# A change to a kernel

A Trainium2 kernel in raw Bass. Each change is traced through the code before it is run; then its result is given, and at the end why.

## The inputs

From the reference program:

~~~python
kernel_name = 'mk_flamingo_gated_d1_seqx_r8_4a3878'
~~~

The reference program's inputs, by name, type and shape:

~~~text
x: float32 [16, 128, 128]
ctx_1024: float32 [16, 128, 128]
g_xattn: float32 [1]
g_ffn: float32 [1]
L0_xattn_Wq: float32 [128, 128]
L0_xattn_bq: float32 [128]
L0_xattn_Wk: float32 [128, 128]
L0_xattn_bk: float32 [128]
L0_xattn_Wv: float32 [128, 128]
L0_xattn_bv: float32 [128]
L0_xattn_Wo: float32 [128, 128]
L0_xattn_bo: float32 [128]
L0_ffn_gate_w: float32 [128, 8]
L0_ffn_gate_b: float32 [8]
L0_ffn_w1: float32 [8, 128, 512]
L0_ffn_b1: float32 [8, 512]
L0_ffn_w2: float32 [8, 512, 128]
L0_ffn_b2: float32 [8, 128]
~~~

## The kernel

This version passes the check below. Parts that the changes do not touch are left out, as marked.

~~~python
import numpy as np
import concourse.bass as bass
from concourse import mybir
from contextlib import ExitStack
SEQS, QLEN, D = 16, 128, 128
HEADS, HD = 16, 8
EXPERTS, HID = 8, 512
TOKENS = SEQS * QLEN
P = 128
CHUNK = 4
CT = CHUNK * QLEN
CHUNKS = SEQS // CHUNK
PAIRS = HEADS // 2
TERMS = 6
SLOTS = 8
HALVES = 2
ROWS = 64
MAX_SLOT, MAX_STEP = 6, 32
PARTS, RESTS = 4, 3
DX = D + EXPERTS
GROUPS = ((0, 8), (8, 16))
ACT_BLOCKS = 2
NPART = 3
VW = HD + 1
VZ = 2 * VW
HC = HID // P
CAP = TOKENS + P
TILES = TOKENS // P + EXPERTS - 1
RW = DX + 1
WROW = HID + HC * D + HC
WARM = 10
EPS = 1e-5
KEY_PACK = (("wk", D), ("bk", 1))
FIRST_PACK = (("wq", D), ("bq", 1), ("ident", P), ("bv", 1))
LATE_PACK = (("wo", D), ("wo_gate", EXPERTS), ("gate_w", EXPERTS), ("wo_turned", D), ("bo_col", 1), ("one_col", 1), ("eights", EXPERTS), ("region", EXPERTS), ("upto", EXPERTS * EXPERTS),
             ("tiles_no", TILES), ("token_no", SEQS), ("b2f", D), ("my_expert", 1), ("spare", RW))
VALUE_PACK = (("wv", D),)
HALF_PACK = (("identb", P), ("before", P), ("regionb", EXPERTS))
ROW_PACK = (("bo", D), ("bo_gate", EXPERTS), ("gate_b", EXPERTS), ("gates", 2))
TERM_PARTS = {"q": (0, 1, 2, 0, 1, 0), "k": (0, 0, 0, 1, 1, 2)}
def build(nc, io):
    fp32, bf16 = mybir.dt.float32, mybir.dt.bfloat16
    i32, u32 = mybir.dt.int32, mybir.dt.uint32
    ALU, ACT, AX = mybir.AluOpType, mybir.ActivationFunctionType, mybir.AxisListType
    ds = bass.ds
    rows_dram = nc.dram_tensor("rows_dram", [EXPERTS * CAP + P, RW], fp32, kind="Internal").ap()
    with ExitStack() as ctx:
        def sb(name, shape, dt=fp32):
            return ctx.enter_context(nc.sbuf_tensor(name, shape, dt))
        def sem(name):
            return ctx.enter_context(nc.semaphore(name))
# ... lines 52 to 54 left out
        def field(pack, fields, name):
            at = 0
            for n, w in fields:
                if n == name:
                    return packs[pack][:, at:at + w]
                at += w
# ... lines 61 to 68 left out
        identb, before, regionb = (field("half", HALF_PACK, n) for n, _ in HALF_PACK)
# ... lines 70 to 72 left out
        gate_sum = sb("gate_sum", [P, EXPERTS])
        onesb = sb("onesb", [P, P], bf16)
        x_wide = sb("x", [P, SEQS, DX])
        x, x_gate = x_wide[:, :, 0:D], x_wide[:, :, D:DX]
        routed = sb("routed", [P, SEQS, RW])
        x1 = routed[:, :, 0:D]
        row_scale, row_offset = routed[:, :, D], routed[:, :, D + 1]
        wexp = sb("wexp", [P, EXPERTS, WROW])
        xn = wexp[:, :, :].rearrange("p e w -> p (e w)")[:, 0:SEQS * D].rearrange("p (t d) -> p t d", d=D)
        x1_wide, x1_gate = routed[:, :, 0:DX], routed[:, :, D:DX]
        ctxT = sb("ctxT", [P, TOKENS])
        stats = sb("stats", [P, SEQS, 6])
# ... lines 85 to 90 left out
        std = sb("std", [P, SEQS])
        rest = {n: [sb(f"{n}_rest{u}", [P, CT]) for u in range(RESTS)] for n in "kq"}
        part = {n: [sb(f"{n}_part{u}", [P, NPART, CT], bf16) for u in range(PARTS)] for n in "kq"}
        stack = {n: sb(f"{n}_stack", [P, CHUNKS, PAIRS, CT], bf16) for n in "qk"}
        qst, kst = stack["q"], stack["k"]
        vall = sb("vall", [P, SEQS, PAIRS, 2 * VZ])
# ... lines 97 to 120 left out
        R = 6
        spaces = {"qst": qst[:, :, :, :].rearrange("p c g t -> p (c g t)").bitcast(fp32), "ctxT": ctxT[:, :]}
        used = {"qst": 0, "ctxT": 0}
        def take(n, place="qst"):
            used[place] += n
            assert used[place] <= spaces[place].shape[-1]
            return spaces[place][:, used[place] - n:used[place]]
# ... lines 128 to 138 left out
        first_pair, second_pair, shifted_pair = (ctx.enter_context(nc.psum_tensor(f"pair{i}", [P, 2 * CT], fp32))
                                                 for i in range(3))
        act_bank, dve_bank = (ctx.enter_context(nc.psum_tensor(f"bank{i}", [P, CT], fp32)) for i in (6, 7))
        score_pair = (first_pair, second_pair)
        bank = [pair[:, k * CT:(k + 1) * CT] for pair in (first_pair, second_pair, shifted_pair) for k in range(2)]
        bank += [act_bank[:, :], dve_bank[:, :]]
        pv_out = act_bank[:, 0:HALVES * P].rearrange("p (t q) -> p t q", t=HALVES)
        heads_turned = act_bank[:, 256:384]
# ... lines 147 to 153 left out
        s_wv = sem("value_weights_loaded")
        s_xin = [sem(f"x_{c}_loaded") for c in range(CHUNKS)]
        s_cin = [sem(f"ctx_{c}_loaded") for c in range(CHUNKS)]
        s_gates = sem("gates_ready")
        s_clear = sem("stack_chunks_cleared")
        s_minus = [sem(f"minus_one_rows_{c}_loaded") for c in range(CHUNKS)]
        s_ones = sem("ones_ready")
        s_spare = sem("spare_stored")
        s_rstd = sem("rstd_ready")
        s_shift1 = sem("row_shift_ready")
        s_std = sem("deviation_ready")
        s_veps = sem("variance_plus_eps_ready")
        s_key = sem("key_weights_loaded")
        s_first = sem("first_weights_loaded")
        s_row = sem("row_vectors_loaded")
        s_xb = sem("x_plus_bias_ready")
        s_pool = sem("pool_own_order")
        s_xn = {e: sem(f"xn_ready_by_{e}") for e in ("act", "dve")}
        s_xt = sem("xn_transposed")
        s_xtc = sem("xnT_ready")
        s_proj = {n: sem(f"{n}_projected") for n in "kq"}
        s_high = {n: sem(f"{n}_high_part_ready") for n in "kq"}
        s_rest = {n: sem(f"{n}_rest_ready") for n in "kq"}
        s_mid = {n: sem(f"{n}_middle_part_ready") for n in "kq"}
        s_low = {n: sem(f"{n}_low_part_ready") for n in "kq"}
        s_stack = {n: [sem(f"{n}_stack_{c}_filled") for c in range(CHUNKS)] for n in "kq"}
        s_v = sem("v_projected")
        s_vc = sem("v_ready")
        s_chain = sem("dve_own_order")
        s_s1 = sem("score_halves_ready")
        s_mx = sem("maxima_halves_taken")
        s_nm = sem("max_split")
        s_mt = sem("max_transposed")
        s_mtc = sem("max_copied")
        s_mrow = [sem("max_rows_even"), sem("max_rows_odd")]
        s_s2 = sem("shifted_halves_ready")
        s_exp = sem("probs_halves_ready")
        s_pv = sem("pv_done")
        s_ot = sem("pv_evacuated")
        s_ott = sem("pv_transposed")
        s_norm = sem("heads_normalised")
        s_ht = sem("heads_transposed")
        s_htc = sem("headsT_ready")
        s_wo = sem("output_projected")
        s_x1 = sem("x1_ready")
        s_rs = sem("sums_inverted")
        s_xgate = sem("x_gate_products_ready")
        s_xgatec = sem("x_gate_products_taken")
        s_logit = sem("gate_logits_ready")
        s_weight = sem("row_weights_ready")
        s_shift = sem("gate_logits_shifted")
        s_gexp = sem("gate_exp_ready")
        s_oh = sem("choice_ready")
        s_rank = sem("ranks_ready")
        s_routed = sem("routed_rows_ready")
        s_scat = sem("routed_rows_scattered")
        s_tab = sem("tile_table_ready")
        s_padrow = sem("pad_rows_ready")
        s_pad = sem("pads_stored")
        s_tile = [sem(f"tile_loaded_{u}") for u in range(R)]
        s_wexp = sem("expert_weights_loaded")
        s_w1 = sem("w1_in_place")
        s_b2 = sem("b2_split")
        s_scaled = sem("rows_scaled")
        s_tt = sem("rows_transposed")
        s_ttc = sem("rowsT_ready")
        s_up = sem("hidden_ready")
        s_ra = sem("relu_by_act")
        s_rv = sem("relu_by_dve")
        s_down = sem("expert_out_ready")
        s_res = sem("result_ready")
        s_out = [sem(f"result_stored_{u}") for u in range(R)]
        class Order:
            def __init__(self, eng, s):
                self.eng, self.sem, self.n, self.base = eng, s, 0, 0
            def after(self, ins):
                self.n += 1
                ins.then_inc(self.sem, 1)
                self.eng.wait_ge(self.sem, self.base + self.n)
            def loop(self, i, length, since):
                self.base, self.n = since + i * length, 0
        def wait(eng, s, value):
            if not (isinstance(value, int) and value <= 0):
                eng.wait_ge(s, value)
        class Item:
            def __init__(self, n, lag, ring, i=None):
                if i is None:
                    self.no = n - lag
                    self.u, self.lap, self.no2 = self.no % ring, self.no // ring, self.no % 2
                else:
                    k = n - lag
                    self.no, self.u, self.lap, self.no2 = ring * i + k, k % ring, i + k // ring, k % 2
        def pipeline(eng, items, first, ring, one_step, more=None):
            def straight(n):
                one_step(lambda lag: Item(n, lag, ring) if 0 <= n - lag < items else None)
            for n in range(first):
                straight(n)
            with eng.Fori(0, (items - first) // ring) as i:
                for k in range(ring):
                    one_step(lambda lag: Item(first + k, lag, ring, i))
            for n in range(items, items + first):
                straight(n)
                if more:
                    more(n - items)
        LAG_MT, LAG_S2, LAG_PV, LAG_HT, LAG_OUT = 1, 3, 4, 5, 6
        LAG_TURN, LAG_UP, LAG_DOWN = 1, 2, 3
        RANK_BANKS = (None, 0)
        EXPERTS_FIRST = 11
        assert (TILES - EXPERTS_FIRST) % R == 0 and EXPERTS_FIRST >= LAG_DOWN + R - 1
        def attention(one_step):
            for n in range(SEQS + LAG_OUT):
                one_step(n, lambda lag: n - lag if 0 <= n - lag < SEQS else None)
        LAST = CHUNKS - 1
        STATS_STEP = {10: 0, 14: 1, 18: 2}
        RANK_STEP = 17
        def chunk(c):
            return slice(c * CHUNK, (c + 1) * CHUNK)
        def experts(eng, one_step):
            pipeline(eng, TILES, EXPERTS_FIRST, R, one_step)
        def experts_straight(one_step):
            for n in range(TILES + LAG_DOWN):
                one_step(lambda lag: Item(n, lag, R) if 0 <= n - lag < TILES else None)
        def tok(u):
            return slice(u * QLEN, (u + 1) * QLEN)
        ALL_STACK = 16 * TERMS
        def seq_of(n):
            return n // CHUNK, tok(n % CHUNK)
        def pads(eng, parity):
            for e in range(parity, EXPERTS, 2):
                first = eng.value_load(pad_rows[0:1, e:e + 1], min_val=0, max_val=EXPERTS * CAP)
                eng.dma_start(rows_dram[ds(first, P), :], spare).then_inc(s_pad, 16)
        def wide(a, at):
            return a[:, at].unsqueeze(2).to_broadcast([P, at.stop - at.start, EXPERTS])
        def every(a, at):
            return a.unsqueeze(1).to_broadcast([P, at.stop - at.start, EXPERTS])
        def group_ranks(g):
            first, end = GROUPS[g]
            width = end - first + (end == SEQS)
            out = dve_bank[:, 392:] if g == 0 else bank[RANK_BANKS[g]]
            return out[:, 0:width * EXPERTS].rearrange("p (t e) -> p t e", e=EXPERTS)
        block = ctx.enter_context(nc.Block())
        @block.sync
        def _(sp):
            def load_x(c):
                sp.dma_start(x[:, chunk(c), :], io["x"][:, chunk(c), :]).then_inc(s_xin[c], 16)
            def load_ctx(c):
                sp.dma_start(ctxT[:, c * CT:(c + 1) * CT], io["ctxT"][:, c * CT:(c + 1) * CT]).then_inc(s_cin[c], 16)
            def minus_rows(c):
                sp.wait_ge(s_clear, 2 * c + 1)
                sp.dma_start(kst[MAX_SLOT:P:MAX_STEP, c].rearrange("r g t -> r (g t)"),
                             io["minus_ones"].to_broadcast([P // MAX_STEP, PAIRS * CT])).then_inc(s_minus[c], 16)
            def fill(n, c, k):
                sp.wait_ge(s_clear, 2 * c + 1 + (n == "q"))
                if k == 0:
                    sp.wait_ge(s_high[n], c + 1)
                elif k == 1 and c == 0:
                    sp.wait_ge(s_mid[n], 1)
                else:
                    sp.wait_ge(s_low[n], c + 1)
                for s in range(TERMS):
                    if TERM_PARTS[n][s] == k:
                        sp.dma_start(stack[n][s:P:SLOTS, c], part[n][c % PARTS][:, k, :]).then_inc(s_stack[n][c], 16)
            load_x(0)
            sp.wait_ge(s_cin[0], 16)
            load_x(1)
            load_ctx(1)
            load_x(2)
            load_ctx(2)
            minus_rows(0)
            fill("k", 0, 0)
            load_x(3)
            load_ctx(3)
            fill("k", 0, 1)
            fill("k", 0, 2)
            for k in range(NPART):
                fill("q", 0, k)
            minus_rows(1)
            fill("k", 1, 0)
            fill("q", 1, 0)
            for m in range(SEQS):
                c, t = seq_of(m)
                sp.wait_ge(s_mtc, m + 1)
                sp.dma_start(qst[MAX_SLOT:P:MAX_STEP, c, :, t], nmaxT[m % 2][:, :]).then_inc(s_mrow[m % 2], 16)
                if m < 2:
                    fill("kq"[m], 1, 1)
                    fill("kq"[m], 1, 2)
                elif m < 2 + 4 * (CHUNKS - 2):
                    c, step = 2 + (m - 2) // 4, (m - 2) % 4
                    if step == 0:
                        minus_rows(c)
                    if step % 2 == 0:
                        fill("kq"[step // 2], c, 0)
                    else:
                        fill("kq"[step // 2], c, 1)
                        fill("kq"[step // 2], c, 2)
                if m >= SEQS - EXPERTS:
                    e = m - (SEQS - EXPERTS)
                    sp.dma_start(wexp[:, e, :], io["wexp"][e * P:(e + 1) * P, :]).then_inc(s_wexp, 16)
            sp.wait_ge(s_padrow, 1)
            pads(sp, 0)
            sp.wait_ge(s_pad, 16 * EXPERTS)
            sp.wait_ge(s_spare, 16)
            sp.wait_ge(s_scat, 16 * SEQS)
            sp.wait_ge(s_tab, 1)
            def load_tile(item):
                if t := item(0):
                    first = sp.value_load(tab[0:1, ds(t.no + TILES, 1)], min_val=0, max_val=EXPERTS * CAP)
                    wait(sp, s_res, t.no - R + 1)
                    sp.dma_start(rows[t.u], rows_dram[ds(first, P), :]).then_inc(s_tile[t.u], 16)
            experts(sp, load_tile)
        @block.gpsimd
        def _(pool):
            order = Order(pool, s_pool)
            G = nc.gpsimd
            order.after(G.memset(power[:, :], -0.5))
            def clear(n, c):
                G.memset(stack[n][:, c].rearrange("p g t -> p (g t)").bitcast(u32), 0).then_inc(s_clear, 1)
            clear("k", 0)
            clear("q", 0)
            clear("k", 1)
            for c in range(CHUNKS):
                pool.wait_ge(s_veps, c + 1)
                order.after(G.tensor_tensor(rstd[:, chunk(c)], veps[:, chunk(c)], power[:, chunk(c)], ALU.pow))
                G.tensor_tensor(shift[:, chunk(c)], nmean[:, chunk(c)], rstd[:, chunk(c)], ALU.mult).then_inc(s_shift1, 1)
                G.tensor_tensor(std[:, chunk(c)], veps[:, chunk(c)], rstd[:, chunk(c)], ALU.mult).then_inc(s_std, 1)
                if c == 0:
                    clear("q", 1)
                elif c < LAST:
                    clear("kq"[c - 1], 2)
            def lower_parts(n, c):
                u = c % PARTS
                pool.wait_ge(s_rest[n], c + 1)
                order.after(G.tensor_copy(part[n][u][:, 1, :], rest[n][c % RESTS][:, :]))
                G.tensor_tensor(part[n][u][:, 2, :], rest[n][c % RESTS][:, :], part[n][u][:, 1, :], ALU.subtract)\
                 .then_inc(s_low[n], 1)
            def add_bias(c):
                if c == 0:
                    pool.wait_ge(s_gates, 1)
                    pool.wait_ge(s_xn["act"], CHUNKS)
                    pool.wait_ge(s_xn["dve"], CHUNKS)
                pool.wait_ge(s_xgatec, c + 1)
                if c == 0:
                    order.after(G.tensor_tensor(bo_wide, bo_wide, gates[:, 0:1].to_broadcast([P, DX]), ALU.mult))
                G.tensor_tensor(x_wide[:, chunk(c), :], x_wide[:, chunk(c), :], bo_wide.unsqueeze(1).to_broadcast([P, CHUNK, DX]),
                                ALU.add).then_inc(s_xb, 1)
            def invert_std(c):
                pool.wait_ge(s_veps, CHUNKS + c + 1)
                G.tensor_tensor(rstd[:, chunk(c)], veps[:, chunk(c)], power[:, chunk(c)], ALU.pow).then_inc(s_rstd, 1)
                pool.wait_ge(s_rstd, c + 1)
            def gate_logits(c):
                at = chunk(c)
                invert_std(c)
                order.after(G.tensor_tensor(mean_step[:, at], nmean[:, at], mv[:, at, 0], ALU.add))
                order.after(G.tensor_tensor(logit[:, at, :], wide(mean_step, at), every(gate_sum[:, :], at), ALU.mult))
                order.after(G.tensor_tensor(logit[:, at, :], x1_gate[:, at, :], logit[:, at, :], ALU.subtract))
                order.after(G.tensor_tensor(logit[:, at, :], logit[:, at, :], wide(rstd, at), ALU.mult))
                G.tensor_tensor(logit[:, at, :], logit[:, at, :], every(gate_b, at), ALU.add).then_inc(s_logit, 1)
            parts3 = [slice(32 * k, 32 * k + EXPERTS) for k in range(NPART)]
            def split_b2():
                order.after(G.tensor_copy(b2p[:, :], b2f))
                order.after(G.tensor_tensor(b2r[:, :], b2f, b2p[:, :], ALU.subtract))
                order.after(G.tensor_copy(b2m[:, :], b2r[:, :]))
                order.after(G.tensor_copy(b2p[parts3[1], :], b2m[parts3[1], :]))
                G.tensor_tensor(b2p[parts3[2], :], b2r[parts3[2], :], b2m[parts3[2], :], ALU.subtract).then_inc(s_b2, 1)
                pool.wait_ge(s_b2, 1)
            def scatter(first, end):
                for t in range(first, end):
                    pool.indirect_dma_start(rows_dram, bass.IndirectOffsetOnAxis(ap=rowpos[:, t:t + 1], axis=0),
                                            routed[:, t, :], None).then_inc(s_scat, 16)
            lower_parts("k", 1)
            lower_parts("q", 1)
            for n in range(SEQS):
                pool.wait_ge(s_mx, HALVES * (n + 1))
                wait(pool, s_mt, n - 1)
                order.after(G.tensor_copy(nmax[n % 2][:, :, 0, :], smax[n % 2][:, :, :]))
                G.tensor_tensor(nmax[n % 2][:, :, 1, :], smax[n % 2][:, :, :], nmax[n % 2][:, :, 0, :], ALU.subtract)\
                 .then_inc(s_nm, 1)
                if n == 0:
                    lower_parts("k", 2)
                elif n == 1:
                    lower_parts("q", 2)
                elif n == 2:
                    clear("k", LAST)
                    add_bias(0)
                elif n == 3:
                    lower_parts("k", 3)
                elif n == 4:
                    lower_parts("q", 3)
                elif n < 8:
                    if n == 5:
                        clear("q", LAST)
                    add_bias(n - 4)
                elif n == 8:
                    pool.wait_ge(s_w, 16)
                    split_b2()
                elif n == 9:
                    pool.dma_start(rows_dram[EXPERTS * CAP:EXPERTS * CAP + P, :], spare).then_inc(s_spare, 16)
                elif n == 11:
                    gate_logits(0)
                elif n == 14:
                    gate_logits(1)
            pool.wait_ge(s_routed, 1)
            pool.wait_ge(s_weight, 1)
            scatter(0, 2)
            invert_std(2)
            scatter(2, 4)
            invert_std(LAST)
            scatter(4, 8)
            pool.wait_ge(s_routed, 2)
            pool.wait_ge(s_weight, 2)
            scatter(8, SEQS)
            for t in range(TILES):
                pool.wait_ge(s_res, t + 1)
                pool.indirect_dma_start(io["out"], bass.IndirectOffsetOnAxis(
                    ap=tokens[t % R][:, :].bitcast(u32), axis=0), result[t % R], None,
                    bounds_check=TOKENS - 1, oob_is_err=False).then_inc(s_out[t % R], 16)
            for u in range(R):
                pool.wait_ge(s_out[u], 16 * len(range(u, TILES, R)))
        @block.scalar
        def _(act):
            act.dma_start(packs["key"][:, :], io["key"]).then_inc(s_key, 16)
            act.dma_start(ctxT[:, 0:CT], io["ctxT"][:, 0:CT]).then_inc(s_cin[0], 16)
            act.dma_start(packs["first"][:, :], io["first"]).then_inc(s_first, 16)
            act.dma_start(packs["value"][:, :], io["value"]).then_inc(s_wv, 16)
            act.dma_start(packs["row"][:, :], io["row"].to_broadcast([P, packs["row"].shape[1]])).then_inc(s_row, 16)
            act.wait_ge(s_ones, 1)
            nc.scalar.activation(warm_act[:, :], onesb[:, 0:1], ACT.Exp)
            act.wait_ge(s_key, 16)
            def high(n, c, bias):
                act.wait_ge(s_proj[n], c + 1)
                nc.scalar.activation(part[n][c % PARTS][:, 0, :], bank[(4 if n == "k" else 6) + c % 2], ACT.Identity, bias=bias)\
                  .then_inc(s_high[n], 1)
            def middle(n):
                act.wait_ge(s_rest[n], 1)
                nc.scalar.activation(part[n][0][:, 1, :], rest[n][0][:, :], ACT.Copy).then_inc(s_mid[n], 1)
            def normalise(c):
                act.wait_ge(s_shift1, c + 1)
                act.wait_ge(s_xin[c], 16)
                for b in range(c * CHUNK, c * CHUNK + ACT_BLOCKS):
                    ins = nc.scalar.activation(xn[:, b, :], x[:, b, :], ACT.Identity, bias=shift[:, b:b + 1],
                                               scale=rstd[:, b:b + 1])
                ins.then_inc(s_xn["act"], 1)
            def turn_out(c):
                act.wait_ge(s_xt, c + 1)
                act.wait_ge(s_v, c + 1)
                nc.scalar.activation(ctxT[:, c * CT:(c + 1) * CT], bank[c % 2], ACT.Copy).then_inc(s_xtc, 1)
            def values(c):
                if c == 0:
                    act.wait_ge(s_ones, 1)
                act.wait_ge(s_v, c + 1)
                for r in range(2):
                    at = r * (VZ + VW)
                    ins = nc.scalar.activation(
                        vall[:, chunk(c), :, at:at + HD].rearrange("p b j d -> p (b j) d"),
                        bank[2 + c % 2].rearrange("p (m r d) -> p m r d", r=2, d=HD)[:, :, r, :], ACT.Copy)
                ins.then_inc(s_vc, 1)
            high("k", 0, bk)
# ... lines 511 to 520 left out
            act.dma_start(packs["late"][:, :], io["late"]).then_inc(s_w, 16)
            for c in range(1, LAST):
                turn_out(c)
                high("k", c + 1, bk)
                values(c)
                high("q", c, bq)
                normalise(c + 1)
            turn_out(LAST)
            values(LAST)
            high("q", LAST, bq)
            act.wait_ge(s_row, 16)
            nc.scalar.activation(gates[:, :], gate_in, ACT.Tanh).then_inc(s_gates, 1)
            act.wait_ge(s_rest["q"], CHUNKS)
            act.wait_ge(s_w, 16)
            nc.scalar.activation(pv_out, spare[:, 0:P].unsqueeze(1).to_broadcast([P, HALVES, P]), ACT.Copy).then_inc(s_vc, 1)
            def one_step(n, item):
                m, s, v, h = item(LAG_MT), item(LAG_S2), item(LAG_PV), item(LAG_HT)
                for t in range(HALVES):
                    if s is not None:
                        if t == 0:
                            wait(act, s_pv, s - 1)
                        act.wait_ge(s_s2, HALVES * s + t + 1)
                        nc.scalar.activation(probs[s % 2][:, t].rearrange("p h g q -> p (h g q)"), shifted_pair[:, :], ACT.Exp,
                                             scale=HD ** -0.5).then_inc(s_exp, 1)
                    if t == 0:
                        if v is not None:
                            act.wait_ge(s_pv, v + 1)
                        if m is not None:
                            act.wait_ge(s_mt, m + 1)
                        if v is not None:
                            nc.scalar.activation(oT[v % 2][:, :, :], pv_out, ACT.Copy).then_inc(s_ot, 1)
                        if m is not None:
                            wait(act, s_mrow[m % 2], 16 * (m // 2))
                            nc.scalar.activation(nmaxT[m % 2][:, :], max_turned, ACT.Copy).then_inc(s_mtc, 1)
                        if n == SEQS:
                            gate_exp(0)
                if h is not None:
                    act.wait_ge(s_ht, h + 1)
                    wait(act, s_wo, h)
                    nc.scalar.activation(headsT[:, :], heads_turned, ACT.Identity, bias=bv).then_inc(s_htc, 1)
            def gate_exp(g):
                first, end = GROUPS[g]
                act.wait_ge(s_shift, g + 1)
                nc.scalar.activation(escore[:, first:end, :], logit[:, first:end, :], ACT.Exp).then_inc(s_gexp, 1)
# ... lines 565 to 568 left out
            def expert_step(item):
# ... lines 570 to 574 left out
                if t := item(LAG_TURN):
                    act.wait_ge(s_tt, t.no + 1)
                    wait(act, s_up, t.no - R + 1)
                    nc.scalar.activation(rowsT[t.u], bank[0][:, 0:P], ACT.Copy).then_inc(s_ttc, 1)
                if k := item(LAG_UP):
                    act.wait_ge(s_up, k.no + 1)
                    wait(act, s_down, k.no - R + 1)
                    for c in range(2):
                        ins = nc.scalar.activation(hidT[k.u][:, c, :], bank[1 + k.no2][:, c * P:(c + 1) * P], ACT.Relu,
                                                   bias=w1cur[k.u][:, HID + c:HID + c + 1])
                    ins.then_inc(s_ra, 1)
            experts(act, expert_step)
        @block.vector
        def _(dve):
            order = Order(dve, s_chain)
            V = nc.vector
            V.memset(onesb[:, :], 1.0).then_inc(s_ones, 1)
            V.memset(chosenb[:, SEQS, :], 0.0)
            V.memset(vall[:, :, :, VW:VZ + VW], 0.0)
            V.memset(vall[:, :, :, VZ + VW + HD:2 * VZ], 1.0)
            V.memset(vall[:, :, :, HD:VW], 1.0).then_inc(s_ones, 1)
            def ln_stats(c, src):
                for b in range(c * CHUNK, (c + 1) * CHUNK):
                    ins = V.bn_stats(stats[:, b, :], src[:, b, :])
                order.after(ins)
                for b in range(c * CHUNK, (c + 1) * CHUNK):
                    ins = V.bn_aggr(mv[:, b, :], stats[:, b, :])
                order.after(ins)
            def first_stats(c):
                dve.wait_ge(s_xin[c], 16)
                ln_stats(c, x)
                V.tensor_scalar(nmean[:, chunk(c)], mv[:, chunk(c), 0], -1.0, None, ALU.mult)
                V.tensor_scalar(veps[:, chunk(c)], mv[:, chunk(c), 1], EPS, None, ALU.add).then_inc(s_veps, 1)
            def second_stats(c):
                dve.wait_ge(s_x1, CHUNK * (c + 1))
                if c < LAST:
                    ln_stats(c, x1)
                else:
                    order.after(V.bn_stats(stats[:, SEQS - 1, :], x1[:, SEQS - 1, :]))
                    for b in range(c * CHUNK, SEQS):
                        ins = V.bn_aggr(mv[:, b, :], stats[:, b, :])
                    order.after(ins)
                V.tensor_scalar(veps[:, chunk(c)], mv[:, chunk(c), 1], EPS, None, ALU.add).then_inc(s_veps, 1)
            def first_rows(c):
                dve.wait_ge(s_shift1, c + 1)
                for b in range(c * CHUNK + ACT_BLOCKS, (c + 1) * CHUNK):
                    ins = V.tensor_scalar(xn[:, b, :], x[:, b, :], mv[:, b, 0:1], rstd[:, b:b + 1], ALU.subtract, ALU.mult)
                ins.then_inc(s_xn["dve"], 1)
            def take_rest(n, c):
                dve.wait_ge(s_high[n], c + 1)
                wait(dve, s_low[n], c - RESTS + 1)
                V.scalar_tensor_tensor(out=rest[n][c % RESTS][:, :], in0=bank[(4 if n == "k" else 6) + c % 2],
                                       scalar=bk if n == "k" else bq, in1=part[n][c % PARTS][:, 0, :],
                                       op0=ALU.add, op1=ALU.subtract).then_inc(s_rest[n], 1)
            def low_part(n):
                dve.wait_ge(s_mid[n], 1)
                V.tensor_tensor(part[n][0][:, 2, :], rest[n][0][:, :], part[n][0][:, 1, :], ALU.subtract).then_inc(s_low[n], 1)
# ... lines 632 to 641 left out
            low_part("q")
            for c in range(2, CHUNKS):
                first_stats(c)
                take_rest("k", c)
                take_rest("q", c - 1)
                first_rows(c)
            take_rest("q", LAST)
            dve.wait_ge(s_w, 16)
            V.tensor_copy(routed[:, :, DX:RW].bitcast(i32).rearrange("p t o -> p (t o)"), token_no)
            dve.wait_ge(s_gates, 1)
            turned = pv_turned.rearrange("p (j w) -> p j w", w=32)[:, :, 0:VZ].rearrange("p j (r d) -> p j r d", r=2)
            def one_step(n, item):
                q, v, o = item(0), item(LAG_PV), item(LAG_OUT)
                if n == SEQS:
                    shift_logits(0)
                    first_choice(0)
                if q is not None:
                    for t in range(HALVES):
                        if t == 0:
                            wait(dve, s_nm, q - 1)
                        dve.wait_ge(s_s1, HALVES * q + t + 1)
                        V.reduce_max(smax[q % 2][:, :, CHUNK * t:CHUNK * (t + 1)],
                                     score_pair[t][:, :].rearrange("p (h g k) -> p h g k", h=2, g=CHUNK), axis=AX.X)\
                         .then_inc(s_mx, 1)
                if o is not None:
                    dve.wait_ge(s_wo, o + 1)
                if v is not None:
                    dve.wait_ge(s_ott, v + 1)
                    V.reciprocal(rsum[:, :, :], turned[:, :, :, HD]).then_inc(s_rs, 1)
                    dve.wait_ge(s_rs, v + 1)
                    wait(dve, s_ht, v)
                    V.tensor_tensor(heads_out[:, :, :, :], turned[:, :, :, 0:HD],
                                    rsum[:, :, :].unsqueeze(3).to_broadcast([P, PAIRS, 2, HD]), ALU.mult).then_inc(s_norm, 1)
                if o is not None:
                    if o % CHUNK == 0:
                        dve.wait_ge(s_xb, o // CHUNK + 1)
                    V.scalar_tensor_tensor(out=x1_wide[:, o, :], in0=projected, scalar=gates[:, 0:1], in1=x_wide[:, o, :],
                                           op0=ALU.mult, op1=ALU.add).then_inc(s_x1, 1)
                if q is not None and q < CHUNKS:
                    gate_products(q)
                if n == RANK_STEP:
                    row_places(0)
                    row_weights(0)
                if n in STATS_STEP:
                    second_stats(STATS_STEP[n])
                if n == SEQS:
                    second_choice(0)
                elif n == SEQS + 4:
                    gate_logits(2)
                if o is not None and LAST * CHUNK <= o < SEQS - 1:
                    dve.wait_ge(s_x1, o + 1)
                    order.after(V.bn_stats(stats[:, o, :], x1[:, o, :]))
            def gate_products(c):
                at = chunk(c)
                dve.wait_ge(s_xgate, c + 1)
                dve.wait_ge(s_std, c + 1)
                if c == 0:
                    V.tensor_copy(wo_gate, gate_consts[:, 0:EXPERTS])
                    V.tensor_copy(gate_sum[:, :], gate_consts[:, EXPERTS:2 * EXPERTS])
                    V.tensor_copy(bo_gate, gate_consts[:, 2 * EXPERTS:3 * EXPERTS])
                V.tensor_tensor(x_gate[:, at, :], x_gate_out.rearrange("p (t e) -> p t e", e=EXPERTS), wide(std, at), ALU.mult)\
                 .then_inc(s_xgatec, 1)
            def gate_logits(c):
                at = chunk(c)
                order.after(V.tensor_tensor(mean_step[:, at], nmean[:, at], mv[:, at, 0], ALU.add))
                order.after(V.tensor_tensor(logit[:, at, :], wide(mean_step, at), every(gate_sum[:, :], at), ALU.mult))
                order.after(V.tensor_tensor(logit[:, at, :], x1_gate[:, at, :], logit[:, at, :], ALU.subtract))
                dve.wait_ge(s_rstd, c + 1)
                order.after(V.tensor_tensor(logit[:, at, :], logit[:, at, :], wide(rstd, at), ALU.mult))
                order.after(V.tensor_tensor(logit[:, at, :], logit[:, at, :], every(gate_b, at), ALU.add))
            def shift_logits(g):
                at = slice(*GROUPS[g])
                if g == 0:
                    dve.wait_ge(s_logit, 2)
                order.after(V.reduce_max(top[:, at], logit[:, at, :], axis=AX.X))
                V.tensor_tensor(logit[:, at, :], logit[:, at, :], wide(top, at), ALU.subtract).then_inc(s_shift, 1)
            def first_choice(g):
                at = slice(*GROUPS[g])
                dve.wait_ge(s_shift, g + 1)
                order.after(V.scalar_tensor_tensor(out=hit[:, at, :], in0=logit[:, at, :], scalar=0.0, in1=every(eights, at),
                                                   op0=ALU.is_equal, op1=ALU.mult))
                order.after(V.reduce_max(first_no[:, at], hit[:, at, :], axis=AX.X))
                order.after(V.tensor_tensor(hit[:, at, :], every(eights, at), wide(first_no, at), ALU.is_equal))
# ... lines 725 to 739 left out
            def row_weights(g):
                at = slice(*GROUPS[g])
                order.after(V.reduce_sum(esum[:, at], escore[:, at, :], axis=AX.X))
                V.tensor_tensor(alone[:, at], final_no[:, at], first_no[:, at], ALU.is_equal)
                order.after(V.reciprocal(esum[:, at], esum[:, at]))
                V.tensor_tensor(second[:, at], second[:, at], esum[:, at], ALU.mult)
                order.after(V.tensor_tensor(alone[:, at], alone[:, at], esum[:, at], ALU.mult))
                order.after(V.tensor_tensor(weight[:, at], alone[:, at], second[:, at], ALU.max))
                order.after(V.tensor_tensor(row_scale[:, at], weight[:, at], rstd[:, at], ALU.mult))
                V.scalar_tensor_tensor(out=row_offset[:, at], in0=mv[:, at, 0], scalar=-1.0, in1=row_scale[:, at],
                                       op0=ALU.mult, op1=ALU.mult).then_inc(s_weight, 1)
            def row_places(g):
                first, end = GROUPS[g]
                at, ranks = slice(first, end), group_ranks(g)
                dve.wait_ge(s_rank, g + 1)
                dve.wait_ge(s_oh, g + 1)
                order.after(V.tensor_tensor(hit[:, at, :], ranks[:, 0:end - first, :], chosenb[:, at, :], ALU.mult))
                order.after(V.reduce_sum(top[:, at], hit[:, at, :], axis=AX.X))
                V.tensor_copy(rowpos[:, at], top[:, at]).then_inc(s_routed, 1)
                if end == SEQS:
                    V.tensor_copy(pad_rows[:, :], ranks[0:1, end - first, :]).then_inc(s_padrow, 1)
                    order.after(V.tensor_tensor(count[:, :], ranks[:, end - first, :], region, ALU.subtract))
            attention(one_step)
            second_stats(LAST)
            gate_logits(LAST)
            shift_logits(1)
            first_choice(1)
# ... lines 767 to 772 left out
            E88 = [P, EXPERTS, EXPERTS]
            order.after(V.tensor_tensor(tab8[:, :, :], upto, ntiles[:, :].unsqueeze(1).to_broadcast(E88), ALU.mult))
            order.after(V.reduce_sum(ends[:, :], tab8[:, :, :], axis=AX.X))
            ET = [P, TILES, EXPERTS]
            order.after(V.tensor_scalar(adjust[:, :], ntiles[:, :], -float(P), float(CAP), ALU.mult, ALU.add))
            order.after(V.tensor_tensor(past[:, :, :], ends[:, :].unsqueeze(1).to_broadcast(ET),
                                        tiles_no.unsqueeze(2).to_broadcast(ET), ALU.is_le))
            order.after(V.reduce_sum(tile_e[:, :], past[:, :, :], axis=AX.X))
            order.after(V.tensor_tensor(past2[:, :, :], past[:, :, :], adjust[:, :].unsqueeze(1).to_broadcast(ET), ALU.mult))
            order.after(V.reduce_sum(tile_r[:, :], past2[:, :, :], axis=AX.X))
            order.after(V.scalar_tensor_tensor(out=tile_r[:, :], in0=tiles_no[:, :], scalar=float(P), in1=tile_r[:, :],
# ... lines 784 to 790 left out
            def expert_step(item):
# ... lines 792 to 796 left out
                if k := item(LAG_UP):
                    dve.wait_ge(s_up, k.no + 1)
                    dve.wait_ge(s_w1, k.no + 1)
                    for c in range(2, HC):
                        ins = V.tensor_scalar(hidT[k.u][:, c, :], bank[3 + k.no2][:, (c - 2) * P:(c - 1) * P],
                                              w1cur[k.u][:, HID + c:HID + c + 1], 0.0, ALU.add, ALU.max)
                    ins.then_inc(s_rv, 1)
                if d := item(LAG_DOWN):
                    dve.wait_ge(s_down, d.no + 1)
                    wait(dve, s_out[d.u], 16 * d.lap)
                    V.tensor_copy(tokens[d.u][:, :], rows[d.u][:, DX:RW].bitcast(i32))
                    V.scalar_tensor_tensor(out=result[d.u], in0=bank[5 + d.no2][:, 0:D], scalar=gates[:, 1:2],
                                           in1=rows[d.u][:, 0:D], op0=ALU.mult, op1=ALU.add).then_inc(s_res, 1)
            experts(dve, expert_step)
        @block.tensor
        def _(pe):
            M = nc.tensor.matmul
            def at(view):
                return view.rearrange("r c t -> r (c t)")
            pe.wait_ge(s_ones, 1)
            for k in range(WARM):
                M(bank[3], onesb[:, :], onesb[:, 0:1].to_broadcast([P, CT]), start=True, stop=True)
            def key(c):
                pe.wait_ge(s_cin[c], 16)
                wait(pe, s_rest["k"], c - 1)
                M(bank[4 + c % 2], wk, ctxT[:, c * CT:(c + 1) * CT], start=True, stop=True).then_inc(s_proj["k"], 1)
            def value(c):
                wait(pe, s_vc, c - 1)
                for b in range(c * CHUNK, (c + 1) * CHUNK):
                    ins = M(bank[2 + c % 2][:, (b % CHUNK) * D:(b % CHUNK + 1) * D], ctxT[:, b * QLEN:(b + 1) * QLEN], wv,
                            start=True, stop=True)
                ins.then_inc(s_v, 1)
            def turn(c):
                for by in s_xn.values():
                    pe.wait_ge(by, c + 1)
                wait(pe, s_xtc, c - 1)
                for t in range(CHUNK):
                    ins = nc.tensor.transpose(bank[c % 2][:, t * P:(t + 1) * P], xn[:, c * CHUNK + t, :], ident)
                ins.then_inc(s_xt, 1)
            def query(c):
                pe.wait_ge(s_xtc, c + 1)
                wait(pe, s_rest["q"], c - 1)
                M(bank[6 + c % 2], wq, ctxT[:, c * CT:(c + 1) * CT], start=True, stop=True).then_inc(s_proj["q"], 1)
            pe.wait_ge(s_key, 16)
            key(0)
            pe.wait_ge(s_wv, 16)
            value(0)
            pe.wait_ge(s_first, 16)
            for c in range(CHUNKS):
                turn(c)
                if c < LAST:
                    key(c + 1)
                query(c)
                if c < LAST:
                    value(c + 1)
            pe.wait_ge(s_ones, 2)
            pe.wait_ge(s_vc, CHUNKS)
            pe.wait_ge(s_half, 16)
            def rows64(hp):
                return slice(ROWS * hp, ROWS * (hp + 1))
            def one_step(n, item):
                q, m, s, v, h, o = (item(lag) for lag in (0, LAG_MT, LAG_S2, LAG_PV, LAG_HT, LAG_OUT))
                for t in range(HALVES):
                    if s is not None:
                        c, u = seq_of(s)
                        if s == 0 and t == 0:
                            pe.wait_ge(s_rest["k"], CHUNKS)
                        if t == 0:
                            pe.wait_ge(s_mrow[s % 2], 16 * (s // 2 + 1))
                        wait(pe, s_exp, HALVES * s + t)
                        for g in range(CHUNK * t, CHUNK * (t + 1)):
                            for hp in range(2):
                                at = CT * hp + P * (g % CHUNK)
                                ins = M(shifted_pair[:, at:at + P], kst[rows64(hp), c, g, u], qst[rows64(hp), c, g, u],
                                        start=True, stop=True)
                        ins.then_inc(s_s2, 1)
                    if q is not None:
                        c, u = seq_of(q)
                        if q % CHUNK == 0 and t == 0:
                            for n in "kq":
                                pe.wait_ge(s_stack[n][c], ALL_STACK)
                            pe.wait_ge(s_minus[c], 16)
                        wait(pe, s_mx, HALVES * (q - 1) + t + 1)
                        for g in range(CHUNK * t, CHUNK * (t + 1)):
                            for hp in range(2):
                                at = CT * hp + P * (g % CHUNK)
                                ins = M(score_pair[t][:, at:at + P], qst[rows64(hp), c, g, u], kst[rows64(hp), c, g, u],
                                        start=True, stop=True)
                        ins.then_inc(s_s1, 1)
                        if t == 1 and q < CHUNKS:
                            gate_products(q)
                    if t == 0 and v is not None:
                        pe.wait_ge(s_exp, HALVES * (v + 1))
                        wait(pe, s_htc, v - 1)
                        wait(pe, s_ot, v)
                        for half in range(HALVES):
                            for r in range(2):
                                for j in range(CHUNK):
                                    ins = M(pv_out[32 * j:32 * j + VZ, half, :], vall[:, v, CHUNK * half + j, VZ * r:VZ * (r + 1)],
                                            probs[v % 2][:, half, r, j, :], start=r == 0, stop=r == 1)
                        ins.then_inc(s_pv, 1)
                    if t == 0 and m is not None:
                        pe.wait_ge(s_nm, m + 1)
                        wait(pe, s_mtc, m)
                        if m == 0:
                            pe.wait_ge(s_vc, CHUNKS + 1)
                        nc.tensor.transpose(max_turned, nmax[m % 2][:, :, :, :].rearrange("p h s g -> p (h s g)"), identb)\
                          .then_inc(s_mt, 1)
                if v is not None:
# ... lines 906 to 910 left out
                    nc.tensor.transpose(heads_turned, heads_out[:, :, :, :].rearrange("p j r d -> p (j r d)"), ident)\
                      .then_inc(s_ht, 1)
                if o is not None:
                    pe.wait_ge(s_htc, o + 1)
                    wait(pe, s_norm, min(o + LAG_OUT - LAG_PV, SEQS))
                    wait(pe, s_x1, o)
                    if n == RANK_STEP + 1:
                        pe.wait_ge(s_routed, 1)
                    M(projected, headsT[:, :], wo_wide, start=True, stop=True).then_inc(s_wo, 1)
                if n == RANK_STEP:
                    rank(0)
                if v is not None:
                    wait(pe, s_norm, v)
                    wait(pe, s_x1, v - (LAG_OUT - LAG_PV))
                    if v == 0:
                        pe.wait_ge(s_xgatec, CHUNKS)
                    for half in range(HALVES):
                        ins = nc.tensor.transpose(pv_turned[:, half * P:(half + 1) * P], oT[v % 2][:, half, :], ident)
                    ins.then_inc(s_ott, 1)
            def gate_products(c):
                if c == 0:
                    pe.wait_ge(s_w, 16)
                    pe.wait_ge(s_rest["q"], CHUNKS)
                    for k, weights in enumerate((wo_turned, one_col.to_broadcast([P, P]), bo_col.to_broadcast([P, P]))):
                        M(gate_consts[:, k * EXPERTS:(k + 1) * EXPERTS], weights, gate_w, start=True, stop=True)
                wait(pe, s_xgatec, c)
                for t in range(CHUNK):
                    b = c * CHUNK + t
                    ins = M(x_gate_out[:, t * EXPERTS:(t + 1) * EXPERTS], ctxT[:, b * P:(b + 1) * P], gate_w, start=True, stop=True)
                ins.then_inc(s_xgate, 1)
            def rank(g):
                first, end = GROUPS[g]
                ranks, width = group_ranks(g), end - first + (end == SEQS)
                wait(pe, s_oh, g)
                M(ranks, onesb[:, :], regionb.unsqueeze(1).to_broadcast([P, width, EXPERTS]), start=True, stop=False)
                for b in range(first):
                    M(ranks, onesb[:, :], chosenb[:, b:b + 1, :].to_broadcast([P, width, EXPERTS]), start=False, stop=False)
                pe.wait_ge(s_oh, g + 1)
                M(ranks, before, chosenb[:, first:first + width, :], start=False, stop=False)
                last = first + width - 2
                for b in range(first, last + 1):
                    k = b + 1 - first
                    ins = M(ranks[:, k:, :], onesb[:, :], chosenb[:, b:b + 1, :].to_broadcast([P, width - k, EXPERTS]),
                            start=False, stop=b == last)
                ins.then_inc(s_rank, 1)
            attention(one_step)
            pe.wait_ge(s_exp, HALVES * SEQS)
            rank(1)
            pe.wait_ge(s_tab, 1)
            pe.wait_ge(s_wexp, 16 * EXPERTS)
            pe.wait_ge(s_b2, 1)
            def expert_step(item):
                if t := item(LAG_TURN):
                    pe.wait_ge(s_scaled, t.no + 1)
                    wait(pe, s_ttc, t.no)
                    nc.tensor.transpose(bank[0][:, 0:P], scaled[t.u], ident).then_inc(s_tt, 1)
                if k := item(LAG_UP):
                    pe.wait_ge(s_ttc, k.no + 1)
                    pe.wait_ge(s_w1, k.no + 1)
                    wait(pe, s_ra, k.no - 1)
                    wait(pe, s_rv, k.no - 1)
                    for c in range(HC):
                        out = bank[(1 if c < 2 else 3) + k.no2][:, c % 2 * P:(c % 2 + 1) * P]
                        ins = M(out, w1cur[k.u][:, c * P:(c + 1) * P], rowsT[k.u], start=True, stop=True)
                    ins.then_inc(s_up, 1)
                if d := item(LAG_DOWN):
                    e = pe.value_load(tab[0:1, ds(d.no, 1)], min_val=0, max_val=EXPERTS - 1)
                    wait(pe, s_res, d.no - 1)
                    out = bank[5 + d.no2][:, 0:D]
                    M(out, pick[:, ds(d.no, 1)].to_broadcast([P, P]), b2p[:, :], start=True, stop=False)
                    pe.wait_ge(s_ra, d.no + 1)
                    pe.wait_ge(s_rv, d.no + 1)
                    for c in range(HC):
                        ins = M(out, hidT[d.u][:, c, :], wexp[:, ds(e, 1), c * D:(c + 1) * D].rearrange("p a d -> p (a d)"),
                                start=False, stop=c == HC - 1)
                    ins.then_inc(s_down, 1)
            experts_straight(expert_step)
def kernel(x, ctx_1024, g_xattn, g_ffn, L0_xattn_Wq, L0_xattn_bq, L0_xattn_Wk, L0_xattn_bk, L0_xattn_Wv, L0_xattn_bv,
           L0_xattn_Wo, L0_xattn_bo, L0_ffn_gate_w, L0_ffn_gate_b, L0_ffn_w1, L0_ffn_b1, L0_ffn_w2, L0_ffn_b2):
    import concourse.bacc as bacc
    from concourse.bass_utils import run_bass_kernel_spmd
    import ml_dtypes
    a = {k: np.asarray(v) for k, v in dict(
        x=x, ctx=ctx_1024, wq=L0_xattn_Wq, bq=L0_xattn_bq, wk=L0_xattn_Wk, bk=L0_xattn_bk, wv=L0_xattn_Wv,
        bv=L0_xattn_bv, wo=L0_xattn_Wo, bo=L0_xattn_bo, gw=L0_ffn_gate_w, gb=L0_ffn_gate_b, w1=L0_ffn_w1,
        b1=L0_ffn_b1, w2=L0_ffn_w2, b2=L0_ffn_b2, gx=g_xattn, gf=g_ffn).items()}
    def by_parity(w):
        return w.reshape(PAIRS, 2, HD, -1).transpose(1, 2, 0, 3).reshape(D, -1)
    f, e = np.float32, np.arange(EXPERTS)
    spare = np.zeros((P, RW), f)
    spare[:, DX] = np.full(P, TOKENS, np.int32).view(f)
    b2f, mine = np.zeros((P, D), f), np.full((P, 1), -1, f)
    for k in range(NPART):
        b2f[32 * k:32 * k + EXPERTS], mine[32 * k:32 * k + EXPERTS, 0] = a["b2"], e
    values = {
        "wq": by_parity(a["wq"]).T, "wk": by_parity(a["wk"]).T, "wv": a["wv"].T, "wo": a["wo"].T,
        "wo_turned": a["wo"], "bo_col": a["bo"][:, None], "one_col": np.ones((P, 1), f),
        "wo_gate": np.zeros((P, EXPERTS), f), "bo_gate": np.zeros((1, EXPERTS), f),
        "regionb": np.tile((e * (CAP // P)).astype(f), (P, 1)).astype(ml_dtypes.bfloat16),
# ... lines 1010 to 1013 left out
        "eights": np.tile((EXPERTS - e).astype(f), (P, 1)), "region": np.tile((e * CAP).astype(f), (P, 1)),
        "upto": np.tile((e[None, :] <= e[:, None]).astype(f).reshape(1, -1), (P, 1)),
        "tiles_no": np.tile(np.arange(TILES, dtype=f), (P, 1)),
# ... lines 1017 to 1019 left out
    arrays = {
        **{n: np.concatenate([values[k] for k, _ in fields], axis=1)
           for n, fields in (("key", KEY_PACK), ("first", FIRST_PACK), ("value", VALUE_PACK), ("late", LATE_PACK), ("half", HALF_PACK), ("row", ROW_PACK))},
        "minus_ones": np.full((1, PAIRS * CT), -1, ml_dtypes.bfloat16),
        "x": a["x"].transpose(1, 0, 2), "ctxT": a["ctx"].transpose(2, 0, 1).reshape(D, TOKENS),
        "wexp": np.concatenate([a["w2"].reshape(EXPERTS, HC, P, D).transpose(0, 2, 1, 3).reshape(EXPERTS, P, HC * D), a["w1"],
# ... lines 1026 to 1029 left out
    for name, v in arrays.items():
        v = np.ascontiguousarray(v)
        feed[f"in_{name}"] = v
        io[name] = nc.dram_tensor(f"in_{name}", v.shape, mybir.dt.from_np(v.dtype), kind="ExternalInput").ap()
    io["out"] = nc.dram_tensor("out", [TOKENS, D], mybir.dt.float32, kind="ExternalOutput").ap()
# ... lines 1035 to 1038 left out
~~~

## The check

Each version is built for the chip and then run in the instruction-level simulator with its race detector on. The run must end, and the outputs must be finite and agree with the reference within bounds. A version can fail by a data race, a semaphore race, a deadlock, NaN or inf, wrong values, a read of memory that it has not written, or a refusal by the build. The simulator fills memory that was never written with NaN and refuses most reads of bytes that still belong to an earlier tile. The race detector takes semaphore waits and drains, with what follows from them, as order. Queue order serves between TensorE's matmuls and transposes, except in the row-tile case below; on another engine it does not order a compute instruction's write after an earlier compute instruction's read, whatever the distance. It also counts as data races, when nothing orders them, two engines on one PSUM bank and 32-partition quadrant, reads included; two matmuls from different row tiles of one tiling mode into one bank and quadrant; and two Pool instructions in which different Q7 cores both read or both write the same 16 partitions, the cores being counted from each operand's start partition. A wait on an engine's compute instruction covers its earlier compute instructions. Most reads of SBUF or PSUM bytes last written under another tensor's name are refused, padding included.

## Change 1, to the kernel above

~~~diff
--- before.py
+++ after.py
@@ -854,6 +854,9 @@
             pe.wait_ge(s_half, 16)
             def rows64(hp):
                 return slice(ROWS * hp, ROWS * (hp + 1))
+            def spin(into, times):
+                for k in range(times):
+                    M(into, onesb[:, :], onesb[:, 0:1].to_broadcast([P, CT]), start=True, stop=True)
             def one_step(n, item):
                 q, m, s, v, h, o = (item(lag) for lag in (0, LAG_MT, LAG_S2, LAG_PV, LAG_HT, LAG_OUT))
                 for t in range(HALVES):
@@ -956,6 +959,9 @@
             attention(one_step)
             pe.wait_ge(s_exp, HALVES * SEQS)
             rank(1)
+            for landed in range(SEQS - 6, SEQS + 1, 2):
+                pe.wait_ge(s_scat, 16 * landed)
+                spin(bank[6], 11)
             pe.wait_ge(s_tab, 1)
             pe.wait_ge(s_wexp, 16 * EXPERTS)
             pe.wait_ge(s_b2, 1)
~~~

### Trace

1. Hunk 1 adds `spin(into, times)` to the tensor block. Each trip is one matmul of `onesb` against a broadcast column of `onesb`, `[P, CT]` = 128 × 512 fp32, `start=True, stop=True`, with no increment. Hunk 2, after `rank(1)`, adds a loop over `landed`: a wait on `s_scat` at `16 * landed`, then `spin(bank[6], 11)`. It touches `onesb`, PSUM bank 6 and `s_scat`.

2. Trips: `range(SEQS - 6, SEQS + 1, 2)` with SEQS = 16 gives 10, 12, 14, 16. The waits are 160, 192, 224, 256, and 44 matmuls are issued.

3. Operand legality. `bank` has six views from three pairs, then `act_bank[:, :]` and `dve_bank[:, :]`, so `bank[6]` is all of `act_bank`, 512 fp32 = 2048 bytes, one bank. The operands match the warm-up's `M(bank[3], onesb[:, :], ...)`. `onesb` is written by `V.memset(onesb[:, :], 1.0).then_inc(s_ones, 1)` and the tensor block begins with `pe.wait_ge(s_ones, 1)`. The operands are sound.

4. Does ScalarE still read bank 6 when spinning starts? Its printed readers of views in `act_bank` are `oT[...] <- pv_out` and `headsT <- heads_turned`; `max_turned` is defined in left-out lines, and its reader is also on ScalarE. The last `heads_turned` read is h = 15, raising `s_htc` to 16. TensorE waits `pe.wait_ge(s_htc, o + 1)` with o = 15, that is 16, before the last projection. That wait covers the earlier `pv_out` and `max_turned` reads on ScalarE. `gate_exp` reads SBUF. No ScalarE conflict.

5. Does VectorE touch bank 6? `rank(1)` uses `RANK_BANKS[1] = 0`, so its reader is on bank 0. The definitions of `projected` and `pv_turned` are left out. Even so, meeting 160 needs at least one of scatters 8 to 15, since scatters 0 to 7 give only 128. Pool issues those after `pool.wait_ge(s_routed, 2)`, and VectorE reaches that increment in `row_places(1)`, after attention and its reads. In the experts, `bank[5 + d.no2]` is bank 6 for odd tiles; its first matmul has `start=True` and follows on TensorE. Queue order serves there, with full 128-row operands on both sides. The stale sums are cleared.

6. Can the new waits hang? `scatter(8, SEQS)` needs `s_routed` 2 and `s_weight` 2. The former needs `s_rank` 2, raised by `rank(1)`, which stands before the loop. All 16 scatters give 16 × 16 = 256. Nothing they need comes from TensorE's later instructions. No cycle.

7. Which increments meet each value? Every scatter runs `pool.indirect_dma_start(rows_dram, ...).then_inc(s_scat, 16)` on one semaphore. Between `scatter(0, 2)`, `scatter(2, 4)`, `scatter(4, 8)` and `scatter(8, SEQS)` Pool waits on `s_rstd`, `s_routed` and `s_weight`, or on VectorE through `s_veps`, never on `s_scat`. Scatters 8 to 15 are issued by a bare loop.

8. Is a partial count then determinate? At 160, ten scatters' worth of increments must have landed, but with all sixteen issued they may come from different scatters: scatter 8 and 9 last, or scatter 0 still in flight. The Trainium skill's DMA page states that DMAs through one engine are not ordered in completion, and that when DMAs in flight share one semaphore, a later one's early engine completions can fill the count. So 160 can be met by different increments, likewise 192 and 224. Nothing holds later increments back until TensorE has passed its wait.

9. Was this already present? The older wait, `sp.wait_ge(s_scat, 16 * SEQS)`, asks for the full 256, which only all sixteen can meet. The repeated partial waits elsewhere use split semaphores: `s_mrow` by parity, `s_tile` and `s_out` by slot. For `s_mrow`, copy m + 2 follows ScalarE's `wait(act, s_mrow[m % 2], ...)`, so one transfer is outstanding per semaphore. The new waits lack such a gate.

10. Does the result depend on the partial wait? The spins read only `onesb`, and the SP side still waits for 256 before loading tiles, so the values would remain right. The fault lies in the wait itself.

11. Weighing: bank 6, operands and progress close. The wait at 160 on a semaphore shared by ungated scatters is ambiguous on every schedule and is met first. The forecast is a semaphore race at that wait; the remaining doubt is whether the checker treats Pool's scatters as completing in queue order.

Verdict before the run: it fails with a semaphore race (chance of passing: 14 in 100).

### Result

The version failed with a semaphore race.

~~~text
SemaphoreRace: PE (I-3772) waits for semaphore $180 routed_rows_scattered >= 160, which can be met by Pool (I-758) (incremented it to 16), Pool (I-761) (incremented it to 32), Pool (I-767) (incremented it to 48), Pool (I-770) (incremented it to 64), Pool (I-776) (incremented it to 80), Pool (I-779) (incremented it to 96), Pool (I-782) (incremented it to 112), Pool (I-785) (incremented it to 128), Pool (I-790) (incremented it to 144), Pool (I-793) (incremented it to 160) and also by Pool (I-782) (incremented it to 112), Pool (I-785) (incremented it to 128), Pool (I-790) (incremented it to 144), Pool (I-793) (incremented it to 160), Pool (I-796) (incremented it to 176), Pool (I-799) (incremented it to 192), Pool (I-802) (incremented it to 208), Pool (I-805) (incremented it to 224), Pool (I-808) (incremented it to 240), Pool (I-811) (incremented it to 256): on hardware the wait may pass aft
~~~

## Trying a fix

Steps 7 and 8 found it: PE's wait for `routed_rows_scattered` >= 160 can be met without Pool's I-758 to I-776 when increments to 256 count instead. The message is cut after "aft". Each partial wait needs its own semaphore, asked for its full total.

~~~diff
--- before.py
+++ after.py
@@ -207,5 +207,5 @@
         s_rank = sem("ranks_ready")
         s_routed = sem("routed_rows_ready")
-        s_scat = sem("routed_rows_scattered")
+        s_scat = [sem(f"routed_rows_{k}_scattered") for k in range(4)]
         s_tab = sem("tile_table_ready")
         s_padrow = sem("pad_rows_ready")
@@ -354,5 +354,6 @@
             sp.wait_ge(s_pad, 16 * EXPERTS)
             sp.wait_ge(s_spare, 16)
-            sp.wait_ge(s_scat, 16 * SEQS)
+            for k, s in enumerate(s_scat):
+                sp.wait_ge(s, 16 * (2 if k else SEQS - 6))
             sp.wait_ge(s_tab, 1)
             def load_tile(item):
@@ -420,5 +421,5 @@
                 for t in range(first, end):
                     pool.indirect_dma_start(rows_dram, bass.IndirectOffsetOnAxis(ap=rowpos[:, t:t + 1], axis=0),
-                                            routed[:, t, :], None).then_inc(s_scat, 16)
+                                            routed[:, t, :], None).then_inc(s_scat[max(0, (t - (SEQS - 8)) // 2)], 16)
             lower_parts("k", 1)
             lower_parts("q", 1)
@@ -960,6 +961,6 @@
             pe.wait_ge(s_exp, HALVES * SEQS)
             rank(1)
-            for landed in range(SEQS - 6, SEQS + 1, 2):
-                pe.wait_ge(s_scat, 16 * landed)
+            for k, s in enumerate(s_scat):
+                pe.wait_ge(s, 16 * (2 if k else SEQS - 6))
                 spin(bank[6], 11)
             pe.wait_ge(s_tab, 1)
~~~

Scatters 0 to 9 give 160 on the first semaphore; each later pair gives 32 on its own. Every wait asks for all increments of its semaphore, so none can be met by others, and SP still waits for all sixteen scatters. The 44 matmuls stay. Three more semaphores should fit. The remaining risks are a use of `s_scat` in left-out lines and a conflict on bank 6 that the first fault hid; both look small. Chance of passing: 90 in 100.

The patched version passed the check.

The run confirms that the four semaphores remove the race; the patched version was not run on a chip. The patch cures the fault, keeps four waits and 44 matmuls, and adds no order between scatters. The second set also lacks I-779, which "I-758 to I-776" leaves out. "Needs its own semaphore" is too strong: a Pool wait on `s_scat` between groups would also order later increments. That no left-out line uses `s_scat` was a guess.

## Why change 1 failed

The rule comes from the message: a wait must not be satisfiable by different sets of increments. For a `>=` wait, a later increment is harmless when it is ordered after the wait or after the increments that the wait counted. Before the change, `sp.wait_ge(s_scat, 16 * SEQS)` was the only printed wait on `s_scat`, and its total needs all sixteen scatters.

On a chip the wait could pass with earlier rows still in flight, but the printed code leaves the output unharmed (not run): the spins read only `onesb`, and SP still waits for 256 before loading tiles.

The trace in hindsight. Steps 7 and 8 decided it, and the message bears them out. Step 1 has a wrong dtype: `onesb` is bf16, so the broadcast operand is 128 × 512 bf16 and only the PSUM output is fp32. Step 4's list of printed readers is incomplete: `high("q", c, bq)` with c = 2 also reads `bank[6]` on ScalarE, but before attention, so its conclusion stands. Step 5 likewise passes over VectorE's `take_rest("q", c - 1)` with c = 3, which reads `bank[6]`; TensorE waits for it at `pe.wait_ge(s_rest["q"], CHUNKS)` in `gate_products(0)`, before the spins. Its words "the stale sums are cleared" are also loose: `start=True` clears the written-bits and overwrites the columns that the matmul writes, and the other columns keep their data. None of these slips touches the fault. Step 5 rested partly on left-out lines: the call of `row_places(1)` and the definitions of `projected` and `pv_turned` are not printed. The result of the change settles the doubt left in step 11: the checker does not take Pool's scatters as completing in queue order. The patched version also spins on bank 6, so step 5's bank doubt found no objection there in the simulator.

To carry over. When a wait is added at a partial count of a semaphore, check whether a different subset of its increments could reach that count, as it can with several DMAs in flight. Where nothing orders the later increments after the wait or after the counted increments, add such an order, or use a semaphore per group and wait for its full total.
